# A change to a kernel

A Trainium2 kernel in raw Bass. Each change is traced through the code before it is run; then its result is given, and at the end why.

## The inputs

From the reference program:

~~~python
kernel_name = 'mk_gnn_resnorm_d2_gnn_r8_ef6e15'
~~~

The reference program's inputs, by name, type and shape:

~~~text
x: float32 [6250, 128]
src: int32 [206250]
dst: int32 [206250]
edge_type_8: int32 [206250]
edge_weight: float32 [206250]
L0_gnn_rel_emb: float32 [8, 128, 128]
L1_gnn_W_msg: float32 [128, 128]
L1_gnn_b_msg: float32 [128]
L1_gnn_W_att: float32 [256, 1]
L1_gnn_b_att: float32 [1]
L1_gnn_W_ih: float32 [384, 128]
L1_gnn_b_ih: float32 [384]
L1_gnn_W_hh: float32 [384, 128]
L1_gnn_b_hh: float32 [384]
L1_gnn_gamma: float32 [128]
L1_gnn_beta: float32 [128]
~~~

## The kernel

This version passes the check below. Parts that the changes do not touch are left out, as marked.

~~~python
import concourse.bass as bass
from concourse import mybir
# ... lines 3 to 9 stand in the diff
ACT = mybir.ActivationFunctionType
AX = mybir.AxisListType
P = 128
NODES = 6250
FEAT = 128
RELS = 8
EDGES = 206250
EPS = 1e-5
TILES = 13
GROUP = TILES * P
GROUPS = -(-EDGES // GROUP)
LAST_EDGES = EDGES - (GROUPS - 1) * GROUP
SLOTS = 4
ROUNDS = GROUPS // SLOTS
WINDOW = 58
WINDOWS = -(-NODES // WINDOW)
BLOCKS = -(-NODES // P)
LAST_ROWS = NODES - (BLOCKS - 1) * P
PADDED = BLOCKS * P
SUM_COLS = PADDED + WINDOW
CHUNK = 448
# ... lines 31 to 53 stand in the diff
    with ctx:
        def sb(name, shape, dt=F32):
            return ctx.enter_context(nc.sbuf_tensor(name, shape, dt))
        def sem(name):
# ... lines 58 to 64 stand in the diff
        ones = sb("ones", [P, P])
        window_iota_i = sb("window_iota_i", [P, WINDOW], I32)
# ... lines 67 to 84 left out
        sums_t = node_space[:, PADDED:]
        att_rows = sb("att_rows", [P, SUM_COLS])
# ... lines 87 to 113 stand in the diff
        out_slots = sb("out_slots", [P, 4, MSG_ROW])
        stats = sb("stats", [P, BLOCKS, 6])
# ... lines 116 to 121 left out
        miss = sb("miss", [P, TILES + 1])
# ... lines 123 to 129 stand in the diff
        raw_dst_big = att_rows[:, 2 * GROUP:3 * GROUP]
        raw_key = raw_dst_big
# ... lines 132 to 147 stand in the diff
        ident_made = sem("ident_made")
        consts_made = sem("consts_made")
        consts_cast = sem("consts_cast")
        prep_step = sem("prep_step")
        diag_ready = sem("diag_ready")
# ... lines 153 to 159 stand in the diff
        edges_turned = sem("edges_turned")
# ... lines 161 to 173 left out
        sums_clear = sem("sums_clear")
        gathers_begun = sem("gathers_begun")
        class GatherSems:
            def __init__(self, tag, slots):
                self.words_here = [sem(f"words_here_{tag}{s}") for s in range(slots)]
                self.rows_here = [sem(f"rows_here_{tag}{s}") for s in range(slots)]
                self.sigmoids_ready = sem(f"sigmoids_ready_{tag}")
                self.shifted = sem(f"shifted_{tag}")
# ... lines 182 to 206 stand in the diff
        sum_turned = sem("sum_turned")
# ... lines 208 to 216 left out
        msg_biased = sem("msg_biased")
        msg_stored = [sem(f"msg_stored{s}") for s in range(4)]
        att_mm = sem("att_mm")
        att_copied = sem("att_copied")
        att_end_clear = sem("att_end_clear")
# ... lines 222 to 236 left out
        y_stats = sem("y_stats")
# ... lines 238 to 247 stand in the diff
                    body(r * 4 + s, r, s)
            body(BLOCKS - 1, (BLOCKS - 1) // 4, 0)
        def msg_block(i):
            return row_space[:, columns(i, MSG_ALL)]
        def columns(i, width):
            return slice(i * width, (i + 1) * width) if isinstance(i, int) else bass.ds(i * width, width)
        def by_case(engine, windows_fit, every):
            case_value = engine.value_load(case_i[0:1, 0:1], min_val=0, max_val=1)
            with engine.If(case_value < 1):
# ... lines 257 to 267 stand in the diff
                         edge_table[:, columns(g, WORD_COLS)]).then_inc(here, 16)
        @block.sync
        def _(sp):
            sp.wait_ge(pads_set, 5)
# ... lines 272 to 285 left out
            sp.dma_start(edge_table, edge_words.rearrange("p g w t -> p (g w t)")).then_inc(words_stored, 16)
            over_blocks(sp, load_x)
            sp.wait_ge(words_stored, 16)
            def words_layer0():
# ... lines 290 to 297 stand in the diff
                    with sp.Fori(0, GROUPS) as g:
                        sp.wait_ge(sems.added, g * WINDOWS + 1)
                        load_words(sp, g, 0, sems.words_here[0])
                return run
            by_case(sp, words_layer0, words_all(0))
            def load_xa(i, r, s):
                sp.wait_ge(rows_added, i + 1)
# ... lines 305 to 329 stand in the diff
                sp.dma_start(out[bass.ds(i * P, rows), :], out_slots[0:rows, s, 0:FEAT])\
# ... lines 331 to 335 left out
        def _(pool):
# ... lines 337 to 346 left out
            pool.affine_select(out=ident[:, :], in_=ident[:, :], compare_op=ALU.not_equal, fill=1.0,
                               base=0, pattern=[[-1, P]], channel_multiplier=1).then_inc(ident_made, 1)
# ... lines 349 to 367 stand in the diff
                pool.sem_inc(gathers_begun, 1)
                for t in range(TILES):
                    pool.indirect_dma_start(
                        out=gathered[:, s, t, 0:width], out_offset=None, in_=table,
# ... lines 372 to 388 stand in the diff
                    with pool.Fori(0, GROUPS) as g:
                        pool.wait_ge(sems.words_here[0], (g + 1) * 16)
                        gather_group(table, width, ROWS_WORD + layer, 0, sems.rows_here[0])
                return run
# ... lines 393 to 411 stand in the diff
                act.sem_inc(msg_stored[s], 16)
                act.sem_inc(out_stored[s], 16)
# ... lines 414 to 434 left out
            def evacuate(i, r, s):
# ... lines 436 to 441 left out
                rows = LAST_ROWS if isinstance(i, int) and i == BLOCKS - 1 else P
                act.dma_start(rel_table[bass.ds(i * P, rows), :], table_slots[0:rows, s, :])\
                   .then_inc(rel_stored[s], 16)
# ... lines 445 to 460 stand in the diff
            by_case(act, counts_layer0, nothing)
# ... lines 462 to 481 left out
            with act.Fori(0, CHUNKS) as j:
                act.wait_ge(att_mm, j + 1)
                nc.scalar.activation(att_rows[:, bass.ds(j * CHUNK, CHUNK)], psum[:, 4, 0:CHUNK], ACT.Copy)\
# ... lines 485 to 520 stand in the diff
                    with act.Fori(0, WINDOWS) as w:
                        act.wait_ge(sems.rows_here[0], (g + 1) * (16 * TILES))
                        act.wait_ge(sems.added, g * WINDOWS + w + 1)
                        for t in range(TILES):
                            last = nc.scalar.activation(
# ... lines 526 to 555 left out
        def _(pe):
            pe.sem_inc(rel_mm, 2)
            pe.sem_inc(x_turned, 4)
            pe.sem_inc(sum_turned, 2)
# ... lines 560 to 570 stand in the diff
            for n in range(2):
                last = nc.tensor.matmul(psum[:, 7, n * GROUPS:(n + 1) * GROUPS], ones[0:GROUPS, :],
# ... lines 573 to 617 left out
            def sum_group(s, half, bank, sems):
                for t in range(TILES):
                    last = nc.tensor.matmul(psum[:, bank, 0:WINDOW], gathered[:, s, t, 0:FEAT],
# ... lines 621 to 627 stand in the diff
                        pe.wait_ge(sems.rows_here[s], (r + 1) * (16 * TILES))
# ... lines 629 to 693 stand in the diff
                    with pe.Fori(0, GROUPS) as g:
                        with pe.Fori(0, WINDOWS) as w:
                            pe.wait_ge(sems.rows_here[0], (g + 1) * (16 * TILES))
# ... lines 697 to 712 left out
            def multiply_x1(i, r, s):
                pe.wait_ge(x1_slot, i + 1)
                pe.wait_ge(msg_biased, i + 3)
# ... lines 716 to 732 stand in the diff
                nc.tensor.matmul(psum[:, 4, 0:CHUNK], att_dst_rep[:, :], nodes_t[:, bass.ds(j * CHUNK, CHUNK)],
# ... lines 734 to 758 left out
        def _(dve):
# ... lines 760 to 762 left out
            dve.sem_inc(rows_added, 4)
            dve.sem_inc(msg_biased, 4)
            dve.sem_inc(att_copied, 1)
# ... lines 766 to 775 stand in the diff
            v.memset(raw_dst_big.bitcast(I32)[96:P, tail], 1 << 20).then_inc(pads_set, 1)
            v.memset(raw_dst.bitcast(I32)[96:P, tail], int(NO_MATCH)).then_inc(pads_set, 1)
            v.memset(raw_src[96:P, tail], 0.0).then_inc(pads_set, 1)
            v.memset(raw_type[96:P, tail], 0.0).then_inc(pads_set, 1)
            v.memset(raw_weight[96:P, tail], 0.0).then_inc(pads_set, 1)
# ... lines 781 to 786 stand in the diff
                for instruction in instructions:
# ... lines 788 to 816 left out
            step(v.scalar_tensor_tensor(raw_type[g, :], raw_src[g, :], float(RELS), raw_type.bitcast(I32)[g, :],
                                        ALU.mult, ALU.add))
            dve.wait_ge(base_spread, 1)
# ... lines 820 to 829 stand in the diff
            v.tensor_sub(tiles(raw_key), tiles(raw_key),
# ... lines 831 to 837 stand in the diff
            v.tensor_add(gate_bias[:, :], b_ih_c[:, 0:2], b_hh_c[:, 0:2])
            v.tensor_scalar(att_dst_rep[:, :], ones[:, :], att_dst[:, 0:1], None, ALU.mult)\
# ... lines 840 to 860 left out
            def select_tile(layer, t, s, half, places):
                if layer == 0:
                    return v.tensor_scalar(select[:, half, t, :], window_iota[:, :], places[:, t:t + 1],
# ... lines 864 to 876 stand in the diff
                        dve.wait_ge(sems.words_here[s], (r + 1) * 16)
                        dve.wait_ge(sems.summed, g + 1)
# ... lines 879 to 926 stand in the diff
                    with dve.Fori(0, GROUPS) as g:
                        with dve.Fori(0, WINDOWS) as w:
                            dve.wait_ge(sems.words_here[0], (g + 1) * 16)
                            done = g * WINDOWS + w
# ... lines 931 to 937 left out
                            for t in range(TILES):
                                last = select_tile(layer, t, 0, 0, in_window)
                            last.then_inc(sems.select_ready, 1)
                            dve.wait_ge(sems.summed, done + 1)
# ... lines 942 to 949 stand in the diff
# ... lines 950 to 982 left out
            def bias_messages(i, r, s):
                dve.wait_ge(msg_mm, i + 3)
                v.tensor_add(msg_block(i), psum[:, 2 + s % 2, 0:MSG_ALL], table_bias[:, :])\
# ... lines 986 to 1014 stand in the diff
            def update(j, half, valid):
                cols = bass.ds(j * CHUNK, CHUNK)
                slot = gru[:, half, :, :]
# ... lines 1018 to 1083 left out
~~~

## The check

Each version is built for the chip and then run in the instruction-level simulator with its race detector on. The run must end, and the outputs must be finite and agree with the reference within bounds. A version can fail by a data race, a semaphore race, a deadlock, NaN or inf, wrong values, a read of memory that it has not written, or a refusal by the build. The simulator fills memory that was never written with NaN and refuses most reads of bytes that still belong to an earlier tile. The race detector takes semaphore waits and drains, with what follows from them, as order. Queue order serves between TensorE's matmuls and transposes, except in the row-tile case below; on another engine it does not order a compute instruction's write after an earlier compute instruction's read, whatever the distance. It also counts as data races, when nothing orders them, two engines on one PSUM bank and 32-partition quadrant, reads included; two matmuls from different row tiles of one tiling mode into one bank and quadrant; and two Pool instructions in which different Q7 cores both read or both write the same 16 partitions, the cores being counted from each operand's start partition. A wait on an engine's compute instruction covers its earlier compute instructions. Most reads of SBUF or PSUM bytes last written under another tensor's name are refused, padding included.

## Change 1, to the kernel above

~~~diff
--- before.py
+++ after.py
@@ -3,7 +3,6 @@
 from contextlib import ExitStack
 F32 = mybir.dt.float32
 I32 = mybir.dt.int32
-BF16 = mybir.dt.bfloat16
 F16 = mybir.dt.float16
 U32 = mybir.dt.uint32
 ALU = mybir.AluOpType
@@ -31,23 +30,25 @@
 CHUNKS = PADDED // CHUNK
 MSG_ROW = FEAT + 1
 MSG_ALL = FEAT + 2
-DENSE = 3
-HI_CHUNK = 8
-HI_CHUNKS = -(-BLOCKS // HI_CHUNK)
-BANK_COLS = HI_CHUNK * WINDOW
-STEPS = DENSE * HI_CHUNKS
+PANEL = 8
+PANELS = -(-GROUPS // PANEL)
+LAST_PANEL = GROUPS - (PANELS - 1) * PANEL
+CHUNK_BLOCKS = 7
+COUNT_CHUNKS = BLOCKS // CHUNK_BLOCKS
+BANK_BLOCKS = 8
+BANKS = -(-BLOCKS // BANK_BLOCKS)
+BANK_COLS = BANK_BLOCKS * WINDOW
+PANEL_COLS = PANEL * WINDOW
 TILE_WINDOW = 16
 KEYS = BLOCKS * TILE_WINDOW
 TILE_START = [min(max(round(P * NODES / EDGES * t) - 5, 0), WINDOW - TILE_WINDOW) for t in range(TILES)]
-SPLITS = 3
-P_ROW = 32
-PQ = P_ROW + SPLITS * HI_CHUNK
-HOT_SLOTS = 3
+HOT_SLOTS = 4
 WORDS = 6
 ROWS_WORD = 4
 COUNT_COLS = BLOCKS * WINDOW
 NO_MATCH = -1.0
-assert TILE_START[-1] + TILE_WINDOW == WINDOW and ROUNDS % 2 == 1 and ROUNDS * SLOTS == GROUPS and (BLOCKS - 1) % 4 == 0 and CHUNKS * CHUNK == PADDED
+assert TILE_START[-1] + TILE_WINDOW == WINDOW and PANELS % 2 == 0 and COUNT_CHUNKS * CHUNK_BLOCKS == BLOCKS
+assert ROUNDS * SLOTS == GROUPS and (BLOCKS - 1) % 4 == 0 and CHUNKS * CHUNK == PADDED
 def build(nc, x, src, dst, edge_type, edge_weight, rel_emb, w_msg, b_msg, w_att, b_att, w_ih, b_ih,
           w_hh, b_hh, gamma, beta, out):
     ctx = ExitStack()
@@ -58,7 +59,7 @@
             return ctx.enter_context(nc.semaphore(name))
         rel_table = nc.dram_tensor("rel_table", (NODES, RELS * FEAT), F32, kind="Internal").ap()
         rel_table_rows = rel_table.rearrange("n (r f) -> (n r) f", r=RELS)
-        count_table = nc.dram_tensor("count_table", (ROUNDS * DENSE, P, COUNT_COLS), F16, kind="Internal").ap()
+        count_table = nc.dram_tensor("count_table", (GROUPS, P, COUNT_COLS), F16, kind="Internal").ap()
         edge_table = nc.dram_tensor("edge_table", (P, GROUPS * WORDS * TILES), I32, kind="Internal").ap()
         msg_table = nc.dram_tensor("msg_table", (NODES, MSG_ROW), F32, kind="Internal").ap()
         ident = sb("ident", [P, P])
@@ -87,27 +88,25 @@
         row_space = sb("row_space", [P, BLOCKS * MSG_ALL])
         node_rows = row_space[:, 0:PADDED]
         msg_rows = row_space[:, :].rearrange("p (b m) -> p b m", b=BLOCKS)
-        gathered = sb("gathered", [P, SLOTS, TILES, MSG_ROW])
+        stage_space = sb("stage_space", [P, COUNT_CHUNKS * CHUNK_BLOCKS * PANEL_COLS // 2])
+        gather_space = stage_space[:, 0:SLOTS * TILES * MSG_ROW]
+        gathered = gather_space.rearrange("p (s t m) -> p s t m", s=SLOTS, t=TILES)
+        counts_out_slots = stage_space[:, SLOTS * TILES * MSG_ROW:SLOTS * TILES * MSG_ROW + COUNT_COLS]\
+            .bitcast(F16).rearrange("p (s n) -> p s n", s=2)
+        counts = stage_space[:, :].bitcast(F16).rearrange("p (c g n) -> p c g n", c=COUNT_CHUNKS, g=PANEL)
         words = sb("words", [P, SLOTS, WORDS, TILES], I32)
         words_f = words[:, :, :, :].bitcast(F32)
         edge_words = node_space[:, 0:GROUPS * WORDS * TILES].bitcast(I32)\
             .rearrange("p (g w t) -> p g w t", g=GROUPS, w=WORDS)
-        counts = sb("counts", [P, DENSE, COUNT_COLS], F16)
-        factors = sb("factors", [P, HI_CHUNKS, BANK_COLS])
+        factors = sb("factors", [P, CHUNK_BLOCKS, PANEL_COLS])
         hot_space = factors[:, :, :].rearrange("p c n -> p (c n)").bitcast(F16)
         key_hot = hot_space[:, 0:HOT_SLOTS * KEYS].rearrange("p (s n) -> p s n", s=HOT_SLOTS)
         lo_hot = hot_space[:, HOT_SLOTS * KEYS:HOT_SLOTS * (KEYS + P)].rearrange("p (s n) -> p s n", s=HOT_SLOTS)
         key_iota = hot_space[:, HOT_SLOTS * (KEYS + P):HOT_SLOTS * (KEYS + P) + KEYS]
-        parts = sb("parts", [P, SPLITS, 2, HI_CHUNKS * HI_CHUNK], BF16)
-        rests = sb("rests", [P, 2, 2, BLOCKS])
-        pq_cols = sb("pq_cols", [P, HI_CHUNKS, PQ], BF16)
-        pq_t = sb("pq_t", [PQ, HI_CHUNKS, P], BF16)
-        q_parts = sb("q_parts", [SPLITS, SUM_COLS], BF16)
-        pq_moving = sb("pq_moving", [PQ, DENSE, BANK_COLS], BF16)
+        q_panel = sb("q_panel", [P, 2, PANEL_COLS])
         tile_starts = sb("tile_starts", [P, TILES])
         in_window = sb("in_window", [P, TILES])
         select = sb("select", [P, 2, TILES, WINDOW])
-        ident_bf16 = sb("ident_bf16", [P, P], BF16)
         x_slots = sb("x_slots", [P, 4, FEAT])
         block_slots = sb("block_slots", [P, 2, P])
         block_slots2 = sb("block_slots2", [P, 2, P])
@@ -123,7 +122,7 @@
         diag = sb("diag", [P, 2, GROUPS])
         case = sb("case", [P, 2])
         group_base = sb("group_base", [P, 1])
-        base_row = sb("base_row", [P, GROUPS + 2 + SLOTS], I32)
+        base_row = sb("base_row", [P, PANEL + GROUPS], I32)
         case_i = sb("case_i", [P, 1], I32)
         raw_src = att_rows[:, 0:GROUP]
         raw_type = att_rows[:, GROUP:2 * GROUP]
@@ -132,16 +131,15 @@
         raw_dst = row_space[:, 0:GROUP]
         raw_weight = row_space[:, GROUP:2 * GROUP]
         raw_lo = row_space[:, 2 * GROUP:3 * GROUP]
-        gather_space = gathered[:, :, :, :].rearrange("p s t m -> p (s t m)")
         w_rows = gather_space[:, 4 * RELS * FEAT:4 * RELS * FEAT + 6 * FEAT].rearrange("p (w g f) -> p w g f", w=2, g=3)
         w_ih_rows = w_rows[:, 0, :, :]
         w_hh_rows = w_rows[:, 1, :, :]
         gru = gather_space[:, 0:12 * CHUNK].rearrange("p (s n c) -> p s n c", s=2, n=6)
-        key_iota_i = counts[:, 0, 0:2 * KEYS].bitcast(I32)
+        key_iota_i = gather_space[:, 5 * RELS * FEAT:5 * RELS * FEAT + KEYS].bitcast(I32)
+        assert 5 * RELS * FEAT + KEYS <= SLOTS * TILES * MSG_ROW
         table_slots = gather_space[:, 0:4 * RELS * FEAT]\
             .rearrange("p (s m) -> p s m", s=4)
         psum = ctx.enter_context(nc.psum_tensor("psum", [P, 8, 512], F32))
-        psum_bf16 = psum[:, :, :].bitcast(BF16)
         pads_set = sem("pads_set")
         raw_here = sem("raw_here")
         weights_here = sem("weights_here")
@@ -153,7 +151,7 @@
         base_spread = sem("base_spread")
         base_ready = sem("base_ready")
         starts_made = sem("starts_made")
-        moving_made = sem("moving_made")
+        base_clear = sem("base_clear")
         key_iota_made = sem("key_iota_made")
         bias_clear = sem("bias_clear")
         planes_ready = sem("planes_ready")
@@ -182,25 +180,18 @@
                 self.select_ready = sem(f"select_ready_{tag}")
                 self.summed = sem(f"summed_{tag}")
                 self.added = sem(f"added_{tag}")
-        one_window = [GatherSems(f"one{layer}_", slots) for layer, slots in ((0, SLOTS), (1, 2))]
+        one_window = GatherSems("one", SLOTS)
         all_windows = [GatherSems(f"all{layer}_", 1) for layer in range(2)]
         hot_ready = sem("hot_ready")
         hot_used = sem("hot_used")
         counts_out = sem("counts_out")
-        counts_stored = [sem(f"counts_stored{s}") for s in range(DENSE)]
-        parts_step = sem("parts_step")
-        pq_cols_ready = sem("pq_cols_ready")
-        q_turned = sem("q_turned")
-        q_copied = sem("q_copied")
-        pq_turned = sem("pq_turned")
-        pq_copied = sem("pq_copied")
-        counts_here = [sem(f"counts_here{s}") for s in range(DENSE)]
-        moving_ready = sem("moving_ready")
-        att_summed = sem("att_summed")
-        att_squashed = sem("att_squashed")
+        counts_stored = [sem(f"counts_stored{s}") for s in range(2)]
+        counts_here = [sem(f"counts_here{c}") for c in range(COUNT_CHUNKS)]
+        q_ready = sem("q_ready")
+        sigmoids_ready = sem("sigmoids_ready")
         factors_ready = sem("factors_ready")
         factors_used = sem("factors_used")
-        dense_summed = sem("dense_summed")
+        panel_added = sem("panel_added")
         sweep_done = [sem(f"sweep_done{layer}") for layer in range(2)]
         xa_here = [sem(f"xa_here{s}") for s in range(4)]
         sum_block = sem("sum_block")
@@ -238,10 +229,8 @@
         out_ready = sem("out_ready")
         out_stored = [sem(f"out_stored{s}") for s in range(4)]
         block = ctx.enter_context(nc.Block())
-        def chunk_width(c):
-            return min(HI_CHUNK, BLOCKS - c * HI_CHUNK) * WINDOW
-        def chunk_cols(c):
-            return slice(c * HI_CHUNK * WINDOW, c * HI_CHUNK * WINDOW + chunk_width(c))
+        def bank_width(c):
+            return min(BANK_BLOCKS, BLOCKS - c * BANK_BLOCKS) * WINDOW
         def over_blocks(engine, body):
             with engine.Fori(0, (BLOCKS - 1) // 4) as r:
                 for s in range(4):
@@ -257,11 +246,12 @@
                 windows_fit()
             with engine.Else():
                 every()
-        def over_rounds(engine, body):
-            with engine.Fori(0, ROUNDS // 2) as q:
+        def over_panels(engine, body):
+            with engine.Fori(0, PANELS // 2 - 1) as turn:
                 for parity in range(2):
-                    body(q * 2 + parity, q, parity)
-            body(ROUNDS - 1, ROUNDS // 2, 0)
+                    body(turn * 2 + parity, turn, parity, PANEL)
+            body(PANELS - 2, PANELS // 2 - 1, 0, PANEL)
+            body(PANELS - 1, PANELS // 2 - 1, 1, LAST_PANEL)
         WORD_COLS = WORDS * TILES
         def load_words(sp, g, s, here):
             sp.dma_start(words[:, s, :, :].rearrange("p w t -> p (w t)"),
@@ -290,8 +280,8 @@
                 with sp.Fori(0, ROUNDS) as r:
                     for s in range(SLOTS):
                         g = r * SLOTS + s
-                        sp.wait_ge(one_window[0].added, g + 1)
-                        load_words(sp, g, s, one_window[0].words_here[s])
+                        sp.wait_ge(one_window.added, g + 1)
+                        load_words(sp, g, s, one_window.words_here[s])
             def words_all(layer):
                 sems = all_windows[layer]
                 def run():
@@ -305,25 +295,26 @@
                 rows = LAST_ROWS if isinstance(i, int) and i == BLOCKS - 1 else P
                 sp.dma_start(x_slots[0:rows, s, :], x[bass.ds(i * P, rows), :]).then_inc(xa_here[s], 16)
             over_blocks(sp, load_xa)
-            def store_messages(i, r, s):
-                sp.wait_ge(msg_biased, i + 5)
-                rows = LAST_ROWS if isinstance(i, int) and i == BLOCKS - 1 else P
-                sp.dma_start(msg_table[bass.ds(i * P, rows), :], msg_block(i)[0:rows, 0:MSG_ROW])\
-                  .then_inc(msg_stored[s], 16)
-            over_blocks(sp, store_messages)
-            def loads_layer1():
-                for s in range(DENSE):
-                    sp.wait_ge(counts_stored[s], 16 * (ROUNDS + 1))
-                def loads(r, q, parity):
-                    sems = one_window[1]
-                    sp.wait_ge(sems.summed, r + 1)
-                    load_words(sp, r * SLOTS + DENSE, parity, sems.words_here[parity])
-                    for s in range(DENSE):
-                        sp.wait_ge(factors_ready, r * STEPS + HI_CHUNKS * (s + 1))
-                        counts_from = count_table[bass.ds(r * DENSE + s, 1), :, :].rearrange("a p n -> (a p) n")
-                        sp.dma_start(counts[:, s, :], counts_from).then_inc(counts_here[s], 16)
-                over_rounds(sp, loads)
-            by_case(sp, loads_layer1, words_all(1))
+            def counts_layer1():
+                for s in range(2):
+                    sp.wait_ge(counts_stored[s], 16 * (2 * ROUNDS + 1))
+                def load_counts(k, turn, parity, groups):
+                    for c in range(COUNT_CHUNKS):
+                        sp.wait_ge(factors_ready, k * BLOCKS + (c + 1) * CHUNK_BLOCKS)
+                        cols = slice(c * CHUNK_BLOCKS * WINDOW, (c + 1) * CHUNK_BLOCKS * WINDOW)
+                        counts_from = count_table[bass.ds(k * PANEL, groups), :, cols]
+                        sp.dma_start(counts[:, c, 0:groups, :], counts_from.rearrange("g p n -> p g n"))\
+                          .then_inc(counts_here[c], 16)
+                over_panels(sp, load_counts)
+            def tables_layer1():
+                sp.wait_ge(msg_biased, BLOCKS + 4)
+                def store_messages(i, r, s):
+                    rows = LAST_ROWS if isinstance(i, int) and i == BLOCKS - 1 else P
+                    sp.dma_start(msg_table[bass.ds(i * P, rows), :], msg_block(i)[0:rows, 0:MSG_ROW])\
+                      .then_inc(msg_stored[s], 16)
+                over_blocks(sp, store_messages)
+                words_all(1)()
+            by_case(sp, counts_layer1, tables_layer1)
             def store_out(i, r, s):
                 sp.wait_ge(out_ready, i + 1)
                 rows = LAST_ROWS if isinstance(i, int) and i == BLOCKS - 1 else P
@@ -349,19 +340,7 @@
             for t in range(TILES):
                 last = pool.memset(tile_starts[:, t:t + 1], float(TILE_START[t]))
             last.then_inc(starts_made, 1)
-            pool.memset(pq_moving[:, :, :], 0.0).then_inc(moving_made, 1)
-            for part in range(SPLITS):
-                pool.wait_ge(moving_made, part + 1)
-                pool.affine_select(out=pq_moving[:, :, :], in_=pq_moving[:, :, :], compare_op=ALU.not_equal,
-                                   fill=1.0, base=-(P_ROW + part * HI_CHUNK),
-                                   pattern=[[0, DENSE], [-1, HI_CHUNK], [0, WINDOW]],
-                                   channel_multiplier=1).then_inc(moving_made, 1)
-            pool.memset(pq_cols[:, :, :], 0.0).then_inc(moving_made, 1)
-            pool.wait_ge(moving_made, SPLITS + 2)
-            pool.memset(pq_cols[:, :, 0:SPLITS], 1.0).then_inc(moving_made, 1)
-            pool.memset(parts[:, :, :, :], 0.0).then_inc(moving_made, 1)
-            pool.memset(q_parts[:, PADDED:SUM_COLS], 0.0).then_inc(moving_made, 1)
-            pool.memset(base_row[:, :], 0).then_inc(moving_made, 1)
+            pool.memset(base_row[:, :], 0).then_inc(base_clear, 1)
             pool.wait_ge(words_stored, 16)
             pool.memset(sums_t[:, :], 0.0).then_inc(sums_clear, 1)
             def gather_group(table, width, plane, s, rows_here):
@@ -372,17 +351,11 @@
                         in_offset=bass.IndirectOffsetOnAxis(ap=words[:, s, plane, t:t + 1].bitcast(U32),
                                                             axis=0)).then_inc(rows_here, 16)
             def gather_layer0():
-                sems = one_window[0]
+                sems = one_window
                 with pool.Fori(0, ROUNDS) as r:
                     for s in range(SLOTS):
                         pool.wait_ge(sems.words_here[s], (r + 1) * 16)
                         gather_group(rel_table_rows, FEAT, ROWS_WORD, s, sems.rows_here[s])
-            def gather_layer1():
-                sems = one_window[1]
-                def gather(r, q, parity):
-                    pool.wait_ge(sems.words_here[parity], (q + 1) * 16)
-                    gather_group(msg_table, MSG_ROW, ROWS_WORD + 1, parity, sems.rows_here[parity])
-                over_rounds(pool, gather)
             def gather_all(layer, table, width):
                 sems = all_windows[layer]
                 def run():
@@ -393,19 +366,34 @@
             for s in range(4):
                 pool.wait_ge(rel_stored[s], 16 * ((BLOCKS - 1) // 4 + (2 if s == 0 else 1)))
             pool.wait_ge(base_ready, 1)
+            pool.wait_ge(consts_cast, 3)
             by_case(pool, gather_layer0, gather_all(0, rel_table_rows, FEAT))
             pool.wait_ge(rows_added, BLOCKS + 4)
             pool.memset(sums_t[:, :], 0.0).then_inc(sums_clear, 1)
-            for s in range(4):
-                pool.wait_ge(msg_stored[s], 16 * ((BLOCKS - 1) // 4 + (2 if s == 0 else 1)))
-            by_case(pool, gather_layer1, gather_all(1, msg_table, MSG_ROW))
+            def q_windows():
+                def fill(k, turn, parity, groups):
+                    pool.wait_ge(sigmoids_ready, (k + 1) * BLOCKS)
+                    for i in range(groups):
+                        base = pool.value_load(base_row[0:1, bass.ds(k * PANEL + PANEL + i, 1)], min_val=0,
+                                               max_val=NODES - 1)
+                        last = pool.tensor_copy(q_panel[:, parity, i * WINDOW:(i + 1) * WINDOW],
+                                                att_rows[:, bass.ds(base, WINDOW)])
+                    last.then_inc(q_ready, 1)
+                pool.wait_ge(att_copied, CHUNKS + 1)
+                pool.wait_ge(att_end_clear, 1)
+                over_panels(pool, fill)
+            def gather_messages():
+                for s in range(4):
+                    pool.wait_ge(msg_stored[s], 16 * ((BLOCKS - 1) // 4 + (2 if s == 0 else 1)))
+                gather_all(1, msg_table, MSG_ROW)()
+            by_case(pool, q_windows, gather_messages)
         @block.scalar
         def _(act):
             act.sem_inc(rel_act, 2)
             act.sem_inc(x1_copied, 2)
             act.sem_inc(counts_out, 1)
-            act.sem_inc(att_squashed, 3)
-            for s in range(DENSE):
+            act.sem_inc(sigmoids_ready, 2 * BLOCKS)
+            for s in range(2):
                 act.sem_inc(counts_stored[s], 16)
             for s in range(4):
                 act.sem_inc(rel_stored[s], 16)
@@ -445,16 +433,18 @@
             over_blocks(act, evacuate)
             def counts_layer0():
                 with act.Fori(0, ROUNDS) as r:
-                    for s in range(DENSE):
-                        act.wait_ge(hot_used, r * (DENSE * TILES) + TILES * (s + 1) + HOT_SLOTS)
-                        act.wait_ge(counts_stored[s], (r + 1) * 16)
-                        for c in range(HI_CHUNKS):
+                    for s in range(SLOTS):
+                        g = r * SLOTS + s
+                        act.wait_ge(hot_used, g * TILES + TILES + HOT_SLOTS)
+                        act.wait_ge(counts_stored[s % 2], (r * 2 + s // 2 + 1) * 16)
+                        for c in range(BANKS):
                             last = nc.scalar.activation(
-                                counts[:, s, chunk_cols(c)], psum[:, 1 + c, 0:chunk_width(c)], ACT.Copy)
+                                counts_out_slots[:, s % 2, c * BANK_COLS:c * BANK_COLS + bank_width(c)],
+                                psum[:, 1 + c, 0:bank_width(c)], ACT.Copy)
                         last.then_inc(counts_out, 1)
-                        act.wait_ge(counts_out, r * DENSE + s + 2)
-                        counts_to = count_table[bass.ds(r * DENSE + s, 1), :, :].rearrange("a p n -> (a p) n")
-                        act.dma_start(counts_to, counts[:, s, :]).then_inc(counts_stored[s], 16)
+                        act.wait_ge(counts_out, g + 2)
+                        act.dma_start(count_table[bass.ds(g, 1), :, :].rearrange("a p n -> (a p) n"),
+                                      counts_out_slots[:, s % 2, :]).then_inc(counts_stored[s % 2], 16)
             def nothing():
                 act.nop()
             act.wait_ge(base_ready, 1)
@@ -485,36 +475,16 @@
                   .then_inc(att_copied, 1)
             act.wait_ge(att_copied, CHUNKS + 1)
             act.wait_ge(att_end_clear, 1)
-            def fill_moving(n, slot):
-                base = act.value_load(base_row[0:1, bass.ds(n, 1)], min_val=0, max_val=NODES - 1)
-                nc.scalar.activation(
-                    pq_moving[0:SPLITS, slot, :].rearrange("k (h w) -> k h w", h=HI_CHUNK),
-                    q_parts[:, bass.ds(base, WINDOW)].rearrange("k (h w) -> k h w", h=1)
-                    .broadcast_to((SPLITS, HI_CHUNK, WINDOW)), ACT.Copy).then_inc(moving_ready, 1)
             def sigmoids_layer1():
-                sems = one_window[1]
-                act.wait_ge(q_copied, HI_CHUNKS)
-                fill_moving(2, 0)
-                def squash(r, q, parity):
-                    base = act.value_load(base_row[0:1, bass.ds(r * SLOTS + DENSE + 2, 1)], min_val=0,
-                                          max_val=NODES - 1)
-                    for j in range(STEPS):
-                        s, c = divmod(j, HI_CHUNKS)
-                        if c == 2:
-                            fill_moving(r * SLOTS + (s + 3 if s < 2 else 6), (s + 1) % DENSE)
-                        act.wait_ge(att_summed, r * STEPS + j + 1)
-                        act.wait_ge(factors_used, r * STEPS + j + 1)
-                        nc.scalar.activation(factors[:, c, 0:chunk_width(c)],
-                                             psum[:, 4 + j % 3, 0:chunk_width(c)], ACT.Sigmoid)\
-                          .then_inc(att_squashed, 1)
-                        if j < TILES:
-                            if j == 0:
-                                act.wait_ge(sems.rows_here[parity], (q + 1) * (16 * TILES))
-                                act.wait_ge(sems.summed, r + 2)
-                            nc.scalar.activation(select[:, 0, j, :], att_rows[:, bass.ds(base, WINDOW)],
-                                                 ACT.Sigmoid, bias=gathered[:, parity, j, FEAT:MSG_ROW])\
-                              .then_inc(sems.sigmoids_ready, 1)
-                over_rounds(act, squash)
+                act.wait_ge(msg_biased, BLOCKS + 4)
+                def squash(k, turn, parity, groups):
+                    act.wait_ge(q_ready, k + 1)
+                    for b in range(BLOCKS):
+                        act.wait_ge(factors_used, k * BLOCKS + b + 1)
+                        nc.scalar.activation(factors[:, b % CHUNK_BLOCKS, 0:groups * WINDOW],
+                                             q_panel[:, parity, 0:groups * WINDOW], ACT.Sigmoid,
+                                             bias=msg_rows[:, b, FEAT:MSG_ROW]).then_inc(sigmoids_ready, 1)
+                over_panels(act, squash)
             def sigmoids_all():
                 sems = all_windows[1]
                 with act.Fori(0, GROUPS) as g:
@@ -560,11 +530,9 @@
             pe.sem_inc(x1_turned, 2)
             pe.sem_inc(msg_mm, 2)
             pe.sem_inc(y_turned, 2)
-            for layer in range(2):
-                pe.sem_inc(one_window[layer].summed, 2)
+            pe.sem_inc(one_window.summed, 2)
             pe.sem_inc(hot_used, HOT_SLOTS)
-            pe.sem_inc(factors_used, HI_CHUNKS)
-            pe.sem_inc(dense_summed, 1)
+            pe.sem_inc(factors_used, CHUNK_BLOCKS)
             pe.wait_ge(ident_made, 2)
             pe.wait_ge(consts_made, 4)
             pe.wait_ge(diag_ready, 2)
@@ -621,7 +589,7 @@
                                             select[:, half, t, :], start=(t == 0), stop=(t == TILES - 1))
                 last.then_inc(sems.summed, 1)
             def products_layer0():
-                sems = one_window[0]
+                sems = one_window
                 with pe.Fori(0, ROUNDS) as r:
                     for s in range(SLOTS):
                         g = r * SLOTS + s
@@ -629,65 +597,30 @@
                         pe.wait_ge(sems.added, g + SLOTS)
                         pe.wait_ge(sems.select_ready, g + 3)
                         sum_group(s, s % 2, 0, sems)
-                        if s < DENSE:
-                            pe.wait_ge(counts_out, r * DENSE + s + 1)
-                            for t in range(TILES):
-                                n = s * TILES + t
-                                pe.wait_ge(hot_ready, r * (DENSE * TILES) + n + 1)
-                                count_tile(t, n % HOT_SLOTS)
+                        pe.wait_ge(counts_out, g + 1)
+                        for t in range(TILES):
+                            pe.wait_ge(hot_ready, g * TILES + t + 1)
+                            count_tile(t, (s * TILES + t) % HOT_SLOTS)
             def count_tile(t, slot):
-                for c in range(HI_CHUNKS):
-                    blocks = min(HI_CHUNK, BLOCKS - c * HI_CHUNK)
-                    to = psum[:, 1 + c, 0:BANK_COLS].rearrange("p (h w) -> p h w", h=HI_CHUNK)
-                    keys = slice(c * HI_CHUNK * TILE_WINDOW, (c * HI_CHUNK + blocks) * TILE_WINDOW)
+                for c in range(BANKS):
+                    blocks = min(BANK_BLOCKS, BLOCKS - c * BANK_BLOCKS)
+                    to = psum[:, 1 + c, 0:BANK_COLS].rearrange("p (h w) -> p h w", h=BANK_BLOCKS)
+                    keys = slice(c * BANK_BLOCKS * TILE_WINDOW, (c * BANK_BLOCKS + blocks) * TILE_WINDOW)
                     last = nc.tensor.matmul(
                         to[:, 0:blocks, TILE_START[t]:TILE_START[t] + TILE_WINDOW], lo_hot[:, slot, :],
                         key_hot[:, slot, keys].rearrange("p (h w) -> p h w", h=blocks),
                         start=(t == 0), stop=(t == TILES - 1), skip_group_check=True)
                 last.then_inc(hot_used, 1)
-            def add_att(r, j):
-                s, c = divmod(j, HI_CHUNKS)
-                if c == 0:
-                    pe.wait_ge(moving_ready, r * DENSE + s + 1)
-                pe.wait_ge(att_squashed, r * STEPS + j + 1)
-                nc.tensor.matmul(psum[:, 4 + j % 3, 0:chunk_width(c)], pq_t[:, c, :],
-                                 pq_moving[:, s, 0:chunk_width(c)], start=True, stop=True)\
-                  .then_inc(att_summed, 1)
-            def multiply_messages(r, j):
-                s, c = divmod(j, HI_CHUNKS)
-                if c == 0:
-                    pe.wait_ge(one_window[1].added, r * SLOTS + (2, 3, 5)[s])
-                pe.wait_ge(factors_ready, r * STEPS + j + 1 + STEPS)
-                blocks = min(HI_CHUNK, BLOCKS - c * HI_CHUNK)
-                for h in range(blocks):
-                    b = c * HI_CHUNK + h
-                    last = nc.tensor.matmul(psum[:, s, 0:WINDOW], msg_rows[:, b, 0:FEAT],
-                                            factors[:, c, h * WINDOW:(h + 1) * WINDOW],
-                                            start=(b == 0), stop=(b == BLOCKS - 1))
-                last.then_inc(factors_used, 1)
             def products_layer1():
-                sems = one_window[1]
-                pe.wait_ge(pq_copied, 1)
-                add_att(0, 0)
-                add_att(0, 1)
-                def steps(last_round):
-                    def body(r, q, parity):
-                        for j in range(STEPS):
-                            if j + 2 < STEPS:
-                                add_att(r, j + 2)
-                            elif not last_round:
-                                add_att(r + 1, j + 2 - STEPS)
-                            multiply_messages(r, j)
-                            if j == TILES:
-                                pe.wait_ge(sems.rows_here[parity], (q + 1) * (16 * TILES))
-                                pe.wait_ge(sems.select_ready, r + 1)
-                                pe.wait_ge(sems.added, r * SLOTS + 4)
-                                sum_group(parity, 0, 3, sems)
-                    return body
-                with pe.Fori(0, ROUNDS // 2) as q:
-                    for parity in range(2):
-                        steps(False)(q * 2 + parity, q, parity)
-                steps(True)(ROUNDS - 1, ROUNDS // 2, 0)
+                pe.wait_ge(msg_biased, BLOCKS + 4)
+                def multiply(k, turn, parity, groups):
+                    pe.wait_ge(panel_added, k * PANEL + 1)
+                    for b in range(BLOCKS):
+                        pe.wait_ge(factors_ready, (k + 1) * BLOCKS + b + 1)
+                        nc.tensor.matmul(psum[:, parity, 0:groups * WINDOW], msg_rows[:, b, 0:FEAT],
+                                         factors[:, b % CHUNK_BLOCKS, 0:groups * WINDOW],
+                                         start=(b == 0), stop=(b == BLOCKS - 1)).then_inc(factors_used, 1)
+                over_panels(pe, multiply)
             def sum_all(layer):
                 sems = all_windows[layer]
                 def run():
@@ -716,17 +649,6 @@
                 nc.tensor.matmul(psum[:, 2 + s % 2, 0:MSG_ALL], block_slots2[:, s % 2, :], table_w[:, :],
                                  start=True, stop=True).then_inc(msg_mm, 1)
             over_blocks(pe, multiply_x1)
-            pe.wait_ge(pq_cols_ready, 1)
-            for c in range(HI_CHUNKS):
-                pe.wait_ge(q_copied, c) if c >= 1 else None
-                for b in range(c * HI_CHUNK, min((c + 1) * HI_CHUNK, BLOCKS)):
-                    last = nc.tensor.transpose(psum_bf16[0:SPLITS, 5, (b % HI_CHUNK) * P:(b % HI_CHUNK + 1) * P],
-                                               parts[:, :, 1, b], ident_bf16[:, :])
-                last.then_inc(q_turned, 1)
-            for c in range(HI_CHUNKS):
-                last = nc.tensor.transpose(psum_bf16[0:PQ, 7, c * P:(c + 1) * P], pq_cols[:, c, :],
-                                           ident_bf16[:, :])
-            last.then_inc(pq_turned, 1)
             pe.wait_ge(rep_ready, 1)
             with pe.Fori(0, CHUNKS) as j:
                 pe.wait_ge(att_copied, j + 1)
@@ -766,10 +688,11 @@
             dve.sem_inc(h_ready, 2)
             dve.sem_inc(y_block, 2)
             dve.sem_inc(y_copied, 2)
-            dve.sem_inc(one_window[0].select_ready, 2)
-            dve.sem_inc(factors_ready, STEPS)
+            dve.sem_inc(one_window.select_ready, 2)
+            dve.sem_inc(one_window.added, SLOTS)
+            dve.sem_inc(factors_ready, BLOCKS)
+            dve.sem_inc(panel_added, 1)
             for layer in range(2):
-                dve.sem_inc(one_window[layer].added, SLOTS)
                 dve.sem_inc(all_windows[layer].added, 1)
             tail = slice(LAST_EDGES, GROUP)
             v.memset(table_bias[:, MSG_ROW:MSG_ALL], 0.0).then_inc(bias_clear, 1)
@@ -781,6 +704,8 @@
             dve.wait_ge(consts_made, 4)
             v.tensor_copy(window_iota[:, :], window_iota_i[:, :]).then_inc(consts_cast, 1)
             v.tensor_copy(window_start[:, :], window_start_i[:, :]).then_inc(consts_cast, 1)
+            dve.wait_ge(key_iota_made, 1)
+            v.tensor_copy(key_iota, key_iota_i).then_inc(consts_cast, 1)
             g = slice(0, GROUPS)
             steps = [0]
             def step(*instructions):
@@ -820,10 +745,10 @@
             step(v.tensor_reduce(case[:, 0:1], psum[:, 7, GROUPS:2 * GROUPS], AX.X, ALU.max))
             step(v.tensor_scalar(case[:, 1:2], case[:, 0:1], 0.0, None, ALU.is_le),
                  v.tensor_scalar(case[:, 0:1], case[:, 0:1], 0.0, None, ALU.is_gt))
-            dve.wait_ge(moving_made, SPLITS + 6)
+            dve.wait_ge(base_clear, 1)
             step(v.tensor_mul(group_base[g, :], group_lo, case[g, 1:2]),
                  v.tensor_copy(case_i[:, :], case[:, 0:1]),
-                 v.tensor_scalar(base_row[:, 2:2 + GROUPS], psum[:, 7, 0:GROUPS], case[:, 1:2], None, ALU.mult))
+                 v.tensor_scalar(base_row[:, PANEL:PANEL + GROUPS], psum[:, 7, 0:GROUPS], case[:, 1:2], None, ALU.mult))
             step(v.tensor_scalar(raw_dst[g, :], raw_dst[g, :], group_base[g, :], None, ALU.subtract))
             step(v.scalar_tensor_tensor(raw_key[g, :], raw_key.bitcast(I32)[g, :], float(TILE_WINDOW),
                                         raw_dst[g, :], ALU.mult, ALU.add))
@@ -831,7 +756,6 @@
                          starts.rearrange("g (t e) -> g t e", e=1).broadcast_to((GROUPS, TILES, P)))\
              .then_inc(planes_ready, 1)
             dve.drain().then_inc(base_ready, 1)
-            v.tensor_copy(ident_bf16[:, :], ident[:, :])
             dve.wait_ge(gates_turned, 1)
             v.tensor_copy(w_ih_t[:, :, :].rearrange("p g o -> p (g o)"), psum[:, 5, 0:3 * P])
             v.tensor_copy(w_hh_t[:, :, :].rearrange("p g o -> p (g o)"), psum[:, 6, 0:3 * P])
@@ -864,13 +788,13 @@
                                            words_f[:, s, 1, t:t + 1], ALU.is_equal, ALU.mult)
                 return v.scalar_tensor_tensor(select[:, half, t, :], window_iota[:, :], places[:, t:t + 1],
                                               select[:, half, t, :], ALU.is_equal, ALU.mult)
-            def add_window(entry, bank, sems, done):
+            def add_window(entry, columns_from, added, done):
                 base = dve.value_load(base_row[0:1, bass.ds(entry, 1)], min_val=0, max_val=NODES - 1)
-                dve.wait_ge(sems.added, done + SLOTS)
+                dve.wait_ge(added, done)
                 to = sums_t[:, bass.ds(base, WINDOW)]
-                v.tensor_add(to, to, psum[:, bank, 0:WINDOW]).then_inc(sems.added, 1)
+                v.tensor_add(to, to, columns_from).then_inc(added, 1)
             def layer0():
-                sems = one_window[0]
+                sems = one_window
                 with dve.Fori(0, ROUNDS) as r:
                     for s in range(SLOTS):
                         g = r * SLOTS + s
@@ -879,48 +803,38 @@
                         for t in range(TILES):
                             last = select_tile(0, t, s, s % 2, words_f[:, s, 0, :])
                         last.then_inc(sems.select_ready, 1)
-                        for t in range(TILES if s < DENSE else 0):
-                            n = s * TILES + t
-                            dve.wait_ge(hot_used, r * (DENSE * TILES) + n + 1)
-                            v.tensor_scalar(key_hot[:, n % HOT_SLOTS, :], key_iota, words_f[:, s, 2, t:t + 1],
+                        for t in range(TILES):
+                            slot = (s * TILES + t) % HOT_SLOTS
+                            dve.wait_ge(hot_used, g * TILES + t + 1)
+                            v.tensor_scalar(key_hot[:, slot, :], key_iota, words_f[:, s, 2, t:t + 1],
                                             None, ALU.is_equal)
-                            v.tensor_scalar(lo_hot[:, n % HOT_SLOTS, :], key_iota[:, 0:P],
+                            v.tensor_scalar(lo_hot[:, slot, :], key_iota[:, 0:P],
                                             words_f[:, s, 3, t:t + 1], None, ALU.is_equal).then_inc(hot_ready, 1)
                         dve.wait_ge(sems.summed, g + 3)
-                        add_window(g + 2, 0, sems, g)
+                        add_window(g + PANEL, psum[:, 0, 0:WINDOW], sems.added, g + SLOTS)
             def layer1():
-                sems = one_window[1]
-                v.memset(psum[:, DENSE - 1, 0:WINDOW], 0.0).then_inc(sums_clear, 1)
+                v.memset(psum[:, 1, 0:PANEL_COLS], 0.0).then_inc(sums_clear, 1)
                 dve.wait_ge(sums_clear, 3)
-                def add_dense(r, s, k):
-                    back = s == DENSE - 1
-                    dve.wait_ge(factors_used, r * STEPS + HI_CHUNKS * (1 if back else s + 2))
-                    add_window(r * SLOTS + (0 if back else s + 2), s, sems, r * SLOTS + k)
-                def scale(r, q, parity):
-                    for j in range(STEPS):
-                        s, c = divmod(j, HI_CHUNKS)
-                        dve.wait_ge(att_squashed, r * STEPS + j + 4)
-                        dve.wait_ge(counts_here[s], (r + 1) * 16)
-                        v.tensor_mul(factors[:, c, 0:chunk_width(c)], factors[:, c, 0:chunk_width(c)],
-                                     counts[:, s, chunk_cols(c)]).then_inc(factors_ready, 1)
-                        if j < TILES:
-                            if j == 0:
-                                dve.wait_ge(sems.words_here[parity], (q + 1) * 16)
-                            dve.wait_ge(sems.sigmoids_ready, r * TILES + j + 1)
-                            tile = select_tile(1, j, parity, 0, words_f[:, parity, 0, :])
-                            if j == TILES - 1:
-                                tile.then_inc(sems.select_ready, 1)
-                        if j == 1:
-                            add_dense(r, 2, 0)
-                        elif j == 8:
-                            add_dense(r, 0, 1)
-                        elif j == 15:
-                            add_dense(r, 1, 2)
-                        elif j == 17:
-                            dve.wait_ge(sems.summed, r + 3)
-                            add_window(r * SLOTS + DENSE + 2, 3, sems, r * SLOTS + 3)
-                over_rounds(dve, scale)
-                add_dense(ROUNDS, 2, 0)
+                def scale(k, turn, parity, groups):
+                    for b in range(BLOCKS):
+                        c = b // CHUNK_BLOCKS
+                        factor = factors[:, b % CHUNK_BLOCKS, 0:groups * WINDOW]\
+                            .rearrange("p (g w) -> p g w", g=groups)
+                        cols = slice(b % CHUNK_BLOCKS * WINDOW, (b % CHUNK_BLOCKS + 1) * WINDOW)
+                        if b % CHUNK_BLOCKS == 0:
+                            dve.wait_ge(counts_here[c], (k + 1) * 16)
+                        dve.wait_ge(sigmoids_ready, (k + 2) * BLOCKS + b + 1)
+                        v.tensor_mul(factor, factor, counts[:, c, 0:groups, cols]).then_inc(factors_ready, 1)
+                        if b in range(3, 3 + 2 * PANEL, 2):
+                            add_before(k, (b - 3) // 2, 1 - parity)
+                def add_before(k, i, bank):
+                    if i == 0:
+                        dve.wait_ge(factors_used, k * BLOCKS + CHUNK_BLOCKS)
+                    add_window(k * PANEL + i, psum[:, bank, i * WINDOW:(i + 1) * WINDOW], panel_added,
+                               k * PANEL + i + 1)
+                over_panels(dve, scale)
+                for i in range(LAST_PANEL):
+                    add_before(PANELS, i, 1)
             def sweep_all(layer):
                 sems = all_windows[layer]
                 def run():
@@ -942,8 +856,6 @@
                             to = sums_t[:, bass.ds(w * WINDOW, WINDOW)]
                             v.tensor_add(to, to, psum[:, 0, 0:WINDOW]).then_inc(sems.added, 1)
                 return run
-            dve.wait_ge(key_iota_made, 1)
-            v.tensor_copy(key_iota, key_iota_i).then_inc(consts_cast, 1)
             dve.wait_ge(consts_cast, 3)
             dve.wait_ge(sums_clear, 1)
             by_case(dve, layer0, sweep_all(0))
@@ -986,29 +898,6 @@
                  .then_inc(msg_biased, 1)
             over_blocks(dve, bias_messages)
             v.memset(att_rows[:, PADDED:SUM_COLS], 0.0).then_inc(att_end_clear, 1)
-            dve.wait_ge(msg_biased, BLOCKS + 4)
-            dve.wait_ge(moving_made, SPLITS + 6)
-            rest = msg_rows[:, :, FEAT:MSG_ALL].rearrange("p b a -> p a b")
-            for part in range(SPLITS):
-                v.tensor_copy(parts[:, part, :, 0:BLOCKS], rest).then_inc(parts_step, 1)
-                dve.wait_ge(parts_step, 2 * part + 1)
-                if part < SPLITS - 1:
-                    v.tensor_sub(rests[:, part, :, :], rest, parts[:, part, :, 0:BLOCKS]).then_inc(parts_step, 1)
-                    dve.wait_ge(parts_step, 2 * part + 2)
-                    rest = rests[:, part, :, :]
-            for part in range(SPLITS):
-                at = P_ROW + part * HI_CHUNK
-                last = v.tensor_copy(pq_cols[:, :, at:at + HI_CHUNK],
-                                     parts[:, part, 0, :].rearrange("p (c h) -> p c h", c=HI_CHUNKS))
-            last.then_inc(pq_cols_ready, 1)
-            for c in range(HI_CHUNKS):
-                nodes = slice(c * HI_CHUNK * P, min((c + 1) * HI_CHUNK, BLOCKS) * P)
-                dve.wait_ge(q_turned, c + 1)
-                v.tensor_copy(q_parts[:, nodes], psum_bf16[0:SPLITS, 5, 0:nodes.stop - nodes.start])\
-                 .then_inc(q_copied, 1)
-            dve.wait_ge(pq_turned, 1)
-            v.tensor_copy(pq_t[:, :, :].rearrange("k c n -> k (c n)"), psum_bf16[0:PQ, 7, 0:HI_CHUNKS * P])\
-             .then_inc(pq_copied, 1)
             dve.wait_ge(sums_clear, 2)
             by_case(dve, layer1, sweep_all(1))
             dve.drain().then_inc(sweep_done[1], 1)
~~~

### Trace

1. The hunks in order.
 - Constants: PANEL 8, PANELS 16, LAST_PANEL 4, CHUNK_BLOCKS 7, BANKS 7, HOT_SLOTS 4; count_table gets 124 entries.
 - Buffers: `stage_space` holds gathered, counts_out_slots and counts. `q_panel` is new; the bf16 buffers go.
 - `base_row` offset goes from 2 to 8; `key_iota_i` moves to gather_space.
 - Semaphores: base_clear, q_ready, sigmoids_ready and panel_added are new; counts_here now has 7.
 - SP: panel count loads; message stores only in Else.
 - Pool: `consts_cast` wait, `q_windows`.
 - ACT: counts for every group, sigmoids per block.
 - PE: counts for every group, one matmul per block, banks 0 and 1. The transposes go.
 - DVE: early key_iota cast, new `scale` and `add_before`.

2. Shapes. GROUPS = 124, BLOCKS = 49, ROUNDS = 31. stage_space is 7·7·464/2 = 11368 fp32 columns. gathered takes 4·13·129 = 6708 and counts_out_slots the next 2842 (two fp16 slots of 2842), ending at 9550. As fp16, 22736 = 7·8·406, and 406 = 7·58. The hot area needs 4·(784+128)+784 = 4432 of 6496 fp16. SBUF: about 63.6 KB leave, 49.2 KB come. Space falls.

3. Does `key_iota_i` (columns 5120..5903) collide? table_slots end at 4096 and w_rows at 4864. Its Pool writer is on left-out lines ahead of `ident_made`, since every later Pool line is printed. DVE waits `key_iota_made`, then casts. Gathers over these columns follow `pool.wait_ge(consts_cast, 3)`. DVE needs nothing later from Pool for that cast, so no cycle. gru overlaps only after layer 1.

4. Layer 0 counts. DVE waits `hot_used >= g*13+t+1` with 4 pre-added: tile n waits for tile n-4. Slot (13s+t)%4 equals n%4 since 52r is a multiple of 4. PE waits `counts_out >= g+1`: group g-1 is evacuated before banks 1..7 are restarted. ACT waits `hot_used >= g*13+17`, all tiles of g. Store slot s%2: at r=0, s=2 the wait is 32, so the first store is over; last, r=30, s=3: (60+1+1)·16 = 992, which is 61 stores plus 16. DMA waits the copy by `counts_out >= g+2`. All close.

5. Group 123 (s=3) was never counted before and holds padding from edge 1578. Could pads match? raw_dst is -1 there, less a base ≥ 0. raw_key uses either source block 0 or a huge value; 0·16 - 1 - base - start is negative and matches no iota value 0..783, and 2^20·16 exceeds 783. The left-out lines decide which, and neither matches. Whether the `case` test covers tile windows of every fourth group stands in left-out lines; the printed reduction spans all `GROUPS` columns.

6. Is stage_space free at the first count load? SP waits both counts_stored at 16·63: 62 stores plus the pre-add. It has also passed `load_xa`, whose last wait, rows_added 49 with 4 pre-added, implies 45 real increments by DVE after its layer 0 waits on every `summed`, so PE's reads of gathered are over. count_table is fully landed; the Trainium skill's DMA page says the full increment means landed data.

7. Count reloads. SP waits `factors_ready >= k*49+(c+1)*7`, 49 pre-added. k=0 passes; k=1, c=0 needs 56, the seven products of panel 0 chunk 0. DVE waits counts_here[c] at (k+1)·16 once per chunk, so one DMA per semaphore is in flight. Final panel: ds(120, 4), ends at 124; only groups 0..3 are read.

8. q_panel. Pool waits sigmoids_ready (k+1)·49 with 98 pre-added: k=0,1 pass, k=2 needs 147, panel 0 finished. k=15 needs 784, panel 13 finished. Source att_rows is guarded by att_copied 15 and att_end_clear 1; base ≤ 6249, plus 58 = 6307 ≤ 6330. All operands are SBUF, legal for Pool, and each Q7 core keeps its own partitions. base_ready was waited for before value_load.

9. Sigmoid slots. ACT at n = 49k+b waits factors_used ≥ n+1, 7 pre-added: matmul n-7 done; slot b%7 = n%7. DVE waits sigmoids_ready 98+n+1, PE waits factors_ready 49+n+1. ACT's new reading of msg_rows is after `msg_biased >= 53` (4+49). That wait also puts the last hot_space readers behind, since messages follow layer 0. Rows past node 6250 already entered the old product, and counts there are zero.

10. Banks 0 and 1. DVE zeroes bank 1 columns 0:464, waits sums_clear 3. Earlier bank 1 users: ACT's count evacuation precedes its part of the x1 stage, whose messages DVE waited for. PE starts panel 0 in bank 0 after factors_ready 50, behind the memset. DVE reads bank 1 at k=0 while PE writes bank 0. Panel 1 waits panel_added 9, all eight adds of k=0. Panel 2 needs 17, the adds out of bank 0. `add_before` i=0 waits factors_used 49k+7, all of panel k-1. So no shared bank at once.

11. Base entries. Panel k-1, group i has entry 8+8(k-1)+i = 8k+i, as coded. k=0 reads entries 0..7, zeroed by Pool before base_clear, and adds zeros. The tail reads 128..131 of 132 with bank 1, panel 15's bank. Layer 0 uses g+8. Each add waits for panel_added k·8+i+1, so overlapping windows in sums_t are ordered.

12. Can the loop lock? DVE in panel k at b=3 waits for PE's panel k-1, whose factors are made. PE's panel k needs only adds made within panel k-1 (b ≤ 17). ACT at b=7 needs matmul 0 of k, not any later DVE work. Pool needs panel k-2. SP needs the former panel's chunk. No cycle.

13. Removed waits. Message stores and loads leave the dense path; the wait of Pool on msg_stored lives in Else with them (16·14 for s=0, 13 stores plus one). Later overwriting of row_space and gather_space follows sweep_done[1]: DVE's tail waits factors_used 16·49+7, which covers every matmul, sigmoid and q copy. The DVE tensor_mul takes two SBUF inputs starting at partition 0, 3-D equal shapes [P, groups, 58].

14. Arithmetic: layer 1 message times sigmoid(q+p) times edge count, the same quantity the old split product formed, now in fp32. The riskiest new access is the count DMA over gathered and counts_out_slots; counts_stored at 1008 and rows_added close it. Remaining doubt lies in left-out lines. The forecast is a pass.

Verdict before the run: it passes the check (chance of passing: 83 in 100).

### Result

The version passed the check.

## Why change 1 passed

A near version failed with a data race:

~~~text
RaceCondition: Single-core race (core 0)
WRITE(stage_space) without proper synchronization with prior op READ(stage_space) which is DVE instruction #150, but this WRITE is only synchronized with DVE instructions through #149. The current op is SDMA packets on SWDGE queue 0 (qPoolDynamic) engines 0,1,2,3,4,5,6,7,8,9,10,11,12,13,14,15 (#39 on engine 0).
Prior Instruction I-4567 : DVE TensorCopy wait:S[key_iota_made]>=1 out=[dt.float16@factors_set+3648:[[6496, 128], [1, 784]]] in=[dt.int32@stage_space_set+5120:[[11368, 128], [1, 784]]]  update:S[consts_cast]++1
[cut]
~~~

From that version to this one:

~~~diff
--- before.py
+++ after.py
@@ -367,4 +367,5 @@
                 pool.wait_ge(rel_stored[s], 16 * ((BLOCKS - 1) // 4 + (2 if s == 0 else 1)))
             pool.wait_ge(base_ready, 1)
+            pool.wait_ge(consts_cast, 3)
             by_case(pool, gather_layer0, gather_all(0, rel_table_rows, FEAT))
             pool.wait_ge(rows_added, BLOCKS + 4)
@@ -704,4 +705,6 @@
             v.tensor_copy(window_iota[:, :], window_iota_i[:, :]).then_inc(consts_cast, 1)
             v.tensor_copy(window_start[:, :], window_start_i[:, :]).then_inc(consts_cast, 1)
+            dve.wait_ge(key_iota_made, 1)
+            v.tensor_copy(key_iota, key_iota_i).then_inc(consts_cast, 1)
             g = slice(0, GROUPS)
             steps = [0]
@@ -854,6 +857,4 @@
                             v.tensor_add(to, to, psum[:, 0, 0:WINDOW]).then_inc(sems.added, 1)
                 return run
-            dve.wait_ge(key_iota_made, 1)
-            v.tensor_copy(key_iota, key_iota_i).then_inc(consts_cast, 1)
             dve.wait_ge(consts_cast, 3)
             dve.wait_ge(sums_clear, 1)
~~~

The change moves `key_iota_i` from `counts` into `gather_space`, fp32 columns 5120 to 5903 of `stage_space`. The layer-0 slots of `gathered` are 13·129 = 1677 columns each, so slot 3 covers 5031 to 6707 and its gathers overwrite the iota.

The near version ran and raced. A DMA on `qPoolDynamic` wrote `stage_space` while ordered only through DVE #149. DVE #150, the `TensorCopy` reading `stage_space_set+5120`, was not covered. The message does not name the DMA's range; by the printed layout it is likely a slot-3 layer-0 gather. There the cast stood after `dve.drain().then_inc(base_ready, 1)`, and Pool waited before these gathers for `rel_stored`, `base_ready` and the slot's `words_here`, none of which covers the cast.

At least two things now order the pair. Pool executes `pool.wait_ge(consts_cast, 3)` before issuing any gather, and three increments include the cast. The cast also now precedes the drain behind `base_ready`, which Pool already awaited. By the code either should be enough; each alone is not run.

The rule comes from the check's text and the message: a write needs a wait or drain that covers another engine's earlier read. In the earlier kernel the iota lay in `counts`, which gathers never touched, and ACT's writes there came after PE products that needed the DVE's one-hots.

On a chip. No chip run of this version is shown, and a pass in the simulator leaves that open.

The trace in hindsight. The forecast was right. Step 3 decided it: it recomputed columns 5120..5903, named the gathers as the overwriting access and quoted `pool.wait_ge(consts_cast, 3)`, the added line that orders the pair the near version raced on. It did not note the second guard, the cast's new place before the `base_ready` drain, and step 14 ranked the count DMA as riskier.

Step 3 placed the iota's writer, and step 5 the padding keys and the `case` test, on left-out lines. The pass settles those doubts for the simulator and its inputs only.

To carry over. When a scratch view moves into a buffer that DMAs later fill, check that the issuing queue waits for the scratch's last reader; a wait on a drain placed before that reader does not cover it.
